# A change to a kernel

A Trainium2 kernel in Tile for eight cores. Each change is traced through the code before it is run; then its result is given, and at the end why.

## The inputs

From the reference program:

~~~python
kernel_name = 'mk_adaln_d1_jaxref_r4_c004ab'
~~~

The reference program's inputs, by name, type and shape, before any split over the cores:

~~~text
L0_attn_x: bfloat16 [16, 512, 256]
L0_attn_norm_scale: bfloat16 [256]
L0_attn_norm_bias: bfloat16 [256]
L0_attn_W_in: bfloat16 [256, 1024]
L0_attn_conv_w: bfloat16 [512, 3]
L0_attn_conv_b: bfloat16 [512]
L0_attn_W_dt: bfloat16 [512, 512]
L0_attn_b_dt: bfloat16 [512]
L0_attn_A_log: bfloat16 [512, 16]
L0_attn_D_param: bfloat16 [512]
L0_attn_W_B: bfloat16 [512, 16]
L0_attn_W_C: bfloat16 [512, 16]
L0_attn_W_out: bfloat16 [512, 256]
L0_ffn_gate_weight: bfloat16 [16, 256]
L0_ffn_e_bias: bfloat16 [16]
L0_ffn_gate_proj: bfloat16 [16, 128, 256]
L0_ffn_up_proj: bfloat16 [16, 128, 256]
L0_ffn_down_proj: bfloat16 [16, 256, 128]
L0_c: bfloat16 [16, 256]
L0_wmod: bfloat16 [256, 1536]
~~~

## The kernel

This version passes the check below. Parts that the changes do not touch are left out, as marked.

~~~python
from concourse import mybir
import concourse.bass as bass
from concourse.masks import make_identity
F32 = mybir.dt.float32
BF = mybir.dt.bfloat16
A = mybir.AluOpType
AF = mybir.ActivationFunctionType
AX = mybir.AxisListType
CORES = ("core_a", "core_b", "hbm")
NB = 2
S = 512
H = 256
D = 512
# ... lines 14 to 21 stand in the diff
    def __init__(self, *streams):
        self.streams = [[list(e) + [0.0] for e in s] for s in streams]
    def advance(self, step):
        for s in self.streams:
# ... lines 26 to 40 left out
def kernel(tc, ins, outs):
    nc = tc.nc
    with (
        tc.sbuf_pool(name="const", bufs=1) as cp,
        tc.sbuf_pool(name="batch", bufs=2) as bp,
        tc.sbuf_pool(name="work", bufs=3) as wp,
        tc.psum_pool(name="psb", bufs=2) as pb,
        tc.psum_pool(name="psy", bufs=1) as py,
        tc.psum_pool(name="psm", bufs=3) as pm,
        tc.tile_pool(name="dram", bufs=2, space=bass.MemoryType.DRAM) as dp,
        tc.manual_schedule(engines={mybir.EngineType.Activation, mybir.EngineType.DVE, mybir.EngineType.Pool, mybir.EngineType.PE, mybir.EngineType.SP}),
    ):
# ... lines 53 to 85 stand in the diff
        nc.sync.dma_start(out=wout[:], in_=ins["L0_attn_W_out"].rearrange("(k p) m -> p k m", p=128))
        gwr = cp.tile([E, H], BF, name="gwr")
        nc.sync.dma_start(out=gwr[:], in_=ins["L0_ffn_gate_weight"][:, :])
        ebias = cp.tile([128, E], BF, name="ebias")
        nc.sync.dma_start(out=ebias[:], in_=ins["L0_ffn_e_bias"][:].partition_broadcast(128))
        ident = cp.tile([128, 128], BF, name="ident")
        make_identity(nc, ident[:])
        ones = cp.tile([1, 128], BF, name="ones")
        nc.gpsimd.memset(ones[:], 1.0)
# ... lines 95 to 112 stand in the diff
        def mod_rows(b, c):
            ps = psum()
            i = 0
            for k in range(2):
                for lo in range(2):
                    nc.tensor.matmul(ps[:], scT[:, lo, b, k:k + 1].to_broadcast([128, 128]), wmod[:, k, c:c + 512], start=(i == 0), stop=(i == 3))
                    i += 1
            return ps
        def mod_a(b):
            ps = mod_rows(b, 0)
            nc.scalar.copy(rows[b][:, 0, :], ps[:, 0:H])
            nc.scalar.activation(rows[b][:, 1, :], ps[:, H:], AF.Identity, bias=1.0)
# ... lines 125 to 136 stand in the diff
                for m in range(2):
                    i = 0
                    o = (j * 2 + m) * NB
                    for k in range(2):
                        for lo in range(2):
                            nc.tensor.matmul(ps[:, o:o + NB], wmod[:, k, c + m * 128:c + (m + 1) * 128], scT[:, lo, :, k], start=(i == 0), stop=(i == 3))
                            i += 1
            nc.vector.tensor_scalar(cbT[:, 0].rearrange("p m b -> p (m b)"), ps[:, 0:2 * NB], 1.0, None, A.add)
            nc.vector.tensor_copy(cbT[:, 1].rearrange("p m b -> p (m b)"), ps[:, 2 * NB:4 * NB])
        wk = cp.tile([128, 3, 2, D], BF, name="wk")
        def conv_rows():
            cw = wp.tile([128, 3, D], BF, name="cw3", tag="gS", bufs=1)
            for j in range(3):
                ps = psum()
                nc.tensor.matmul(ps[:], ones[:], convr[:].rearrange("o (d k) -> o k d", k=3)[:, j, :], start=True, stop=True)
                nc.scalar.copy(cw[:, j, :], ps[:])
            return cw
# ... lines 154 to 217 stand in the diff
                for k in range(2):
                    nc.tensor.matmul(ps[:], wk[:, j, k, d * 128:(d + 1) * 128], st[b]["xnT"][:, k, j:j + S], start=(i == 0), stop=(i == 5))
                    i += 1
        def proj_z(b, d, ps):
            for k in range(2):
                nc.tensor.matmul(ps[:], win[:, k, D + d * 128:D + (d + 1) * 128], st[b]["xnT"][:, k, 1:S + 1], start=(k == 0), stop=(k == 1))
        def row_c(b):
            xb = st[b]["xb"]
# ... lines 226 to 236 stand in the diff
            for t in range(NT):
                for k in range(4):
                    nc.tensor.matmul(ps[:, t * N:(t + 1) * N], xb[:, k, t * 128:(t + 1) * 128], wbc[:, k, 0:N], start=(k == 0), stop=(k == 3))
            b2 = wp.tile([128, NT, N, 2], BF, name="b2", bufs=1)
            for j in range(2):
                nc.vector.tensor_copy(b2[:, :, :, j], ps[:, 0:NT * N].rearrange("p (a n) -> p a n", a=NT))
            st[b]["b2"] = b2
        def cbc_load(b, g):
            t = bp.tile([128, 4, S], BF, name=f"cbc{g}", bufs=1)
            st[b]["cbc"][g] = t
            nc.sync.dma_start(out=t[:].rearrange("p n s -> p (n s)"),
                              in_=st[b]["cd"][g * 4:(g + 1) * 4, :].rearrange("n s -> (n s)").partition_broadcast(128))
        def diag_b(b, g):
            dB = bp.tile([128, NT, 4, 128], BF, name=f"diagB{g}", bufs=1)
            st[b]["diagB"][g] = dB
            for t in range(NT):
                nc.vector.tensor_mul(
                    dB[:, t].rearrange("p n (a c) -> p n a c", c=2),
                    ident[:].rearrange("p (a c) -> p a c", c=2).unsqueeze(1).to_broadcast([128, 4, 64, 2]),
                    st[b]["b2"][:, t, g * 4:(g + 1) * 4].unsqueeze(2).to_broadcast([128, 4, 64, 2]))
        def proj_dt(b, d, ps):
            for k in range(4):
                nc.tensor.matmul(ps[:], wdt[:, k, d * 128:(d + 1) * 128], st[b]["xb"][:, k, :], start=(k == 0), stop=(k == 3))
        def make_u(b, d, eng):
            u = wp.tile([128, S], BF, name="u", tag="u", bufs=2)
            eng.tensor_mul(u[:], st[b]["dt"][d // 2][:, d % 2, :], st[b]["xb"][:, d, :])
            return u
        def flip_u(b, d, u):
            ps = psum(BF)
            for t in range(NT):
                nc.tensor.transpose(ps[:, t * 128:(t + 1) * 128], u[:, t * 128:(t + 1) * 128], ident[:])
            return ps
        def keep_u(b, d, ps):
            uT = bp.tile([128, NT, 128], BF, name=f"uT{d}")
            nc.vector.tensor_copy(uT[:].rearrange("p a d -> p (a d)"), ps[:, 0:512])
            st[b]["uT"][d] = uT
# ... lines 273 to 329 stand in the diff
            prev = None
            for d in range(4):
                for f, dst, kw in ((proj_x, xb, dict(bias=vf[:, 0, d:d + 1])), (proj_z, zs, {})):
                    ps = psum()
                    f(b, d, ps)
                    if prev:
                        prev()
                    prev = lambda dst=dst, ps=ps, kw=kw, d=d: nc.scalar.activation(dst[:, d, :], ps[:], AF.Identity, **kw)
# ... lines 338 to 346 stand in the diff
            row_b(b)
            yield
        def project_next_dt(b):
            dt = [bp.tile([128, 2, S], F32, name="dt", bufs=3) for _ in range(2)]
            st[b]["dt"] = dt
            prev = None
            for d in range(4):
                ps = psum()
                proj_dt(b, d, ps)
                if prev:
                    prev()
                prev = lambda ps=ps, d=d: nc.scalar.activation(dt[d // 2][:, d % 2, :], ps[:], AF.Identity, bias=vf[:, 1, d:d + 1])
                yield
            prev()
            yield
# ... lines 362 to 379 stand in the diff
                self.s, self.d, self.q = s, d, q
                self.G = 1024 // self.L
                self.nt = self.L // 128
                self.n0 = self.G * q
                self.end = q == N // self.G - 1
                self.last = self.t0 + self.L == S
            def drive(self):
                L, t0, d, S_ = self.L, self.t0, self.d, st[self.b]
# ... lines 388 to 391 left out
                        nc.tensor.matmul(bps[:, j * L + t * 128:j * L + (t + 1) * 128], S_["uT"][d][:, t0 // 128 + t, :],
                                         S_["diagB"][n // 4][:, t0 // 128 + t, n % 4, :],
                                         start=(t0 == 0 or (j * L + t * 128) % 512 == 0), stop=(t0 == 0))
# ... lines 395 to 398 left out
            def decay(self, i):
                L, t0, d = self.L, self.t0, self.d
                self.a = a = abuf[i % len(abuf)]
                if L < self.prev_L:
                    nc.gpsimd.memset(a[:].rearrange("p (g l) -> p g l", l=L)[:, :, 0:1], 0.0)
                for j in range(self.G):
                    n = self.n0 + j
                    nc.scalar.activation(a[:, j * L + 1:(j + 1) * L], st[self.b]["dt"][d // 2][:, d % 2, t0 + 1:t0 + L], AF.Exp, scale=an[:, d, n:n + 1])
            def scan(self):
                self.hs = wp.tile([128, 1024], BF, name="hs")
                nc.vector.tensor_tensor_scan(self.hs[:], self.a[:], self.bps[:], 0.0, A.mult, A.add)
# ... lines 410 to 423 stand in the diff
            def gather(self):
                L, t0, d, S_ = self.L, self.t0, self.d, st[self.b]
                if self.q == 0:
                    ypsum[0] = py.tile([128, 512], F32, name="yp")
                    nc.tensor.matmul(ypsum[0][:, 0:L], diagD[:, d, :], S_["xb"][:, d, t0:t0 + L], start=True, stop=False)
                y = ypsum[0]
                for j in range(self.G):
                    nc.tensor.matmul(y[:, 0:L], ident[:], self.hc[:, j, :], start=False, stop=(self.end and j == self.G - 1))
                if self.end:
                    nc.vector.tensor_mul(S_["zs"][:, d, t0:t0 + L], y[:, 0:L], S_["zs"][:, d, t0:t0 + L])
        ypsum = [None]
        def scans(sides):
            steps = [Step(s, d, q) for s, (b, t0, L) in enumerate(SEGS) for d in range(4) for q in range(N * L // 1024)]
# ... lines 437 to 455 stand in the diff
        gT = cp.tile([128, 2, E, 128], BF, name="gT")
        upT = cp.tile([128, 2, E, 128], BF, name="upT")
        dnT = cp.tile([128, E, H], BF, name="dnT")
        def weights():
            ps = psum(BF)
            for k in range(2):
                nc.tensor.transpose(ps[:, k * E:(k + 1) * E], gwr[:, k * 128:(k + 1) * 128], ident[0:E, 0:E])
# ... lines 463 to 475 left out
            for g in range(4):
                raw = wp.tile([128, 2, 4, 128], BF, name="raw", tag="scr", bufs=1)
                for k in range(2):
                    nc.sync.dma_start(out=raw[:, k], in_=ins["L0_ffn_down_proj"][g * 4:(g + 1) * 4, k * 128:(k + 1) * 128, :].rearrange("e p i -> p e i"))
                ps = psum(BF)
                for e in range(4):
                    for k in range(2):
                        nc.tensor.transpose(ps[:, e * 256 + k * 128:e * 256 + (k + 1) * 128], raw[:, k, e, :], ident[:])
# ... lines 484 to 498 stand in the diff
            ch = wp.tile([128, nt, E], F32, name="ch", bufs=1)
            nc.vector.tensor_add(ch[:], sc[:], ebias[:].unsqueeze(1).to_broadcast([128, nt, E]))
            c4 = ch[:].rearrange("p t (g j) -> p (t g) j", j=4)
            hi = wp.tile([128, nt * 4, 2], F32, name="hi", bufs=1)
            lo = wp.tile([128, nt * 4, 2], F32, name="lo", bufs=1)
            nc.vector.tensor_tensor(hi[:], c4[:, :, 0:2], c4[:, :, 2:4], A.max)
            nc.vector.tensor_tensor(lo[:], c4[:, :, 0:2], c4[:, :, 2:4], A.min)
            t1 = wp.tile([128, 3, nt * 4], F32, name="t1", bufs=1)
            nc.vector.tensor_tensor(t1[:, 0, :], hi[:, :, 0], hi[:, :, 1], A.max)
# ... lines 508 to 531 stand in the diff
            den = wp.tile([128, nt], F32, name="den", bufs=1)
            nc.vector.tensor_reduce(den[:], w[:], AX.X, A.add)
            nc.vector.tensor_scalar(den[:], den[:], 1e-20, None, A.add)
# ... lines 535 to 612 stand in the diff
                (recv,) = cc.sems
# ... lines 614 to 655 stand in the diff
~~~

## The check

Each version is built for the chip and then run in the instruction-level simulator with its race detector on. The run must end, and the outputs must be finite and agree with the reference within bounds. A version can fail by a data race, a semaphore race, a deadlock, NaN or inf, wrong values, a read of memory that it has not written, or a refusal by the build. The simulator fills memory that was never written with NaN and refuses most reads of bytes that still belong to an earlier tile. Tile gives a tile its slot at its first write; tiles of one tag take their slots in the order in which the code first writes them, while other ready work may be reordered; a deadlock over slots is found when the kernel is built.

## Change 1, to the kernel above

~~~diff
--- before.py
+++ after.py
@@ -14,8 +14,9 @@
 N = 16
 E = 16
 NT = S // 128
+LAG = 3
 BIG = 3.0e38
-SEGS = [(0, 0, 512), (1, 0, 256), (1, 256, 256)]
+SEGS = [(0, 0, 512), (1, 0, 256), (1, 256, 128), (1, 384, 128)]
 def input_shard_spec():
     return {"L0_attn_x": (CORES, None, None), "L0_c": (CORES, None)}
 class Streams:
@@ -53,33 +54,33 @@
         def psum(dtype=F32):
             return pm.tile([128, 512 if dtype == F32 else 1024], dtype, name="mm")
         xs = [bp.tile([128, NT, H], BF, name="xt") for _ in range(NB)]
-        for b in range(NB):
-            nc.sync.dma_start(out=xs[b][:], in_=ins["L0_attn_x"][b].rearrange("(a p) h -> p a h", p=128))
-            if b == 0:
-                cT = cp.tile([128, NB, 2], BF, name="cT")
-                for bb in range(NB):
-                    nc.sync.dma_start(out=cT[:, bb, :], in_=ins["L0_c"][bb].rearrange("(k p) -> p k", p=128))
-                wmod = wp.tile([128, 2, 6 * H], BF, name="wmod", tag="scr", bufs=1)
-                wm = ins["L0_wmod"].rearrange("(k p) m -> p k m", p=128)
-                nc.sync.dma_start(out=wmod[:, :, 0:512], in_=wm[:, :, 0:512])
-                win = cp.tile([128, 2, 2 * D], BF, name="win")
-                wi = ins["L0_attn_W_in"].rearrange("(k p) m -> p k m", p=128)
-                nc.sync.dma_start(out=win[:, :, 0:D], in_=wi[:, :, 0:D])
-                convr = cp.tile([1, D * 3], BF, name="convr")
-                nc.sync.dma_start(out=convr[:], in_=ins["L0_attn_conv_w"][:, :].rearrange("d k -> (d k)").unsqueeze(0))
-                vecs = cp.tile([128, 3, 4], BF, name="vecs")
-                nsb = cp.tile([128, 2, 2], BF, name="nsb")
-                for i, k in enumerate(("L0_attn_norm_scale", "L0_attn_norm_bias")):
-                    nc.sync.dma_start(out=nsb[:, i, :], in_=ins[k].rearrange("(k p) -> p k", p=128))
-                for i, k in enumerate(("L0_attn_conv_b", "L0_attn_b_dt", "L0_attn_D_param")):
-                    nc.sync.dma_start(out=vecs[:, i, :], in_=ins[k].rearrange("(k p) -> p k", p=128))
+        cT = cp.tile([128, NB, 2], BF, name="cT")
+        for bb in range(NB):
+            nc.sync.dma_start(out=cT[:, bb, :], in_=ins["L0_c"][bb].rearrange("(k p) -> p k", p=128))
+        for i in range(2):
+            nc.sync.dma_start(out=xs[0][:, 2 * i:2 * i + 2], in_=ins["L0_attn_x"][0, i * 256:(i + 1) * 256].rearrange("(a p) h -> p a h", p=128))
+        convr = cp.tile([1, D * 3], BF, name="convr")
+        nc.sync.dma_start(out=convr[:], in_=ins["L0_attn_conv_w"][:, :].rearrange("d k -> (d k)").unsqueeze(0))
+        wmod = wp.tile([128, 2, 6 * H], BF, name="wmod", tag="scr", bufs=1)
+        wm = ins["L0_wmod"].rearrange("(k p) m -> p k m", p=128)
+        nc.sync.dma_start(out=wmod[:, :, 0:512], in_=wm[:, :, 0:512])
+        win = cp.tile([128, 2, 2 * D], BF, name="win")
+        wi = ins["L0_attn_W_in"].rearrange("(k p) m -> p k m", p=128)
+        nc.sync.dma_start(out=win[:, :, 0:D], in_=wi[:, :, 0:D])
+        vecs = cp.tile([128, 3, 4], BF, name="vecs")
+        nsb = cp.tile([128, 2, 2], BF, name="nsb")
+        for i, k in enumerate(("L0_attn_norm_scale", "L0_attn_norm_bias")):
+            nc.sync.dma_start(out=nsb[:, i, :], in_=ins[k].rearrange("(k p) -> p k", p=128))
+        for i, k in enumerate(("L0_attn_conv_b", "L0_attn_b_dt", "L0_attn_D_param")):
+            nc.sync.dma_start(out=vecs[:, i, :], in_=ins[k].rearrange("(k p) -> p k", p=128))
+        wdt = cp.tile([128, 4, D], BF, name="wdt")
+        nc.sync.dma_start(out=wdt[:], in_=ins["L0_attn_W_dt"].rearrange("(k p) m -> p k m", p=128))
         wbc = cp.tile([128, 4, 2 * N], BF, name="wbc")
         nc.sync.dma_start(out=wbc[:, :, 0:N], in_=ins["L0_attn_W_B"].rearrange("(k p) m -> p k m", p=128))
         nc.sync.dma_start(out=wbc[:, :, N:], in_=ins["L0_attn_W_C"].rearrange("(k p) m -> p k m", p=128))
-        wdt = cp.tile([128, 4, D], BF, name="wdt")
-        nc.sync.dma_start(out=wdt[:], in_=ins["L0_attn_W_dt"].rearrange("(k p) m -> p k m", p=128))
         alog = cp.tile([128, 4, N], BF, name="alog")
         nc.sync.dma_start(out=alog[:], in_=ins["L0_attn_A_log"].rearrange("(k p) n -> p k n", p=128))
+        nc.sync.dma_start(out=xs[1][:], in_=ins["L0_attn_x"][1].rearrange("(a p) h -> p a h", p=128))
         nc.sync.dma_start(out=win[:, :, D:], in_=wi[:, :, D:])
         nc.sync.dma_start(out=wmod[:, :, 512:], in_=wm[:, :, 512:])
         wout = cp.tile([128, 4, H], BF, name="wout")
@@ -95,18 +96,21 @@
         mhalf = cp.tile([128, NT], F32, name="mhalf")
         nc.gpsimd.memset(mhalf[:], -0.5)
         nsf = cp.tile([128, 2, 2], F32, name="nsf")
-        nc.gpsimd.tensor_copy(nsf[:], nsb[:])
         vf = cp.tile([128, 3, 4], F32, name="vf")
-        nc.gpsimd.tensor_copy(vf[:], vecs[:])
+        gsp = cp.tile([128, NT, 10], F32, name="gsp")
+        nc.gpsimd.memset(gsp[:], BIG)
+        tmpp = cp.tile([128, NT, 20], F32, name="tmpp")
+        nc.gpsimd.memset(tmpp[:], BIG)
         abuf = [cp.tile([128, 1024], F32, name=f"abuf{i}") for i in range(4)]
         first = cp.tile([128, 4, N], F32, name="first")
         fix = cp.tile([128, 4, N], BF, name="fix")
         carry = cp.tile([128, 4, N], F32, name="carry")
         scf = cp.tile([128, NB, 2], F32, name="scf")
-        nc.scalar.activation(scf[:], cT[:], AF.Silu)
         scT = cp.tile([128, 2, NB, 2], BF, name="scT")
-        nc.vector.tensor_copy(scT[:, 0], scf[:])
-        nc.vector.tensor_sub(scT[:, 1], scf[:], scT[:, 0])
+        def warm_up(n):
+            ps = psum()
+            for _ in range(n):
+                nc.tensor.matmul(ps[:].rearrange("p (a c) -> p a c", a=4), ident[:], ident[:].unsqueeze(1).to_broadcast([128, 4, 128]), start=True, stop=True)
         rows = [cp.tile([128, 2, H], BF, name=f"rows{b}") for b in range(NB)]
         gate = [cp.tile([128, 2, H], BF, name=f"gate{b}") for b in range(NB)]
         cbT = cp.tile([128, 2, 2, NB], F32, name="cbT")
@@ -125,12 +129,15 @@
         def mod_gates(b):
             for j, c in enumerate((512, 1024)):
                 ps = mod_rows(b, c)
+                yield
                 src = ps[:, 0:H] if j == 0 else ps[:, H:]
-                sm = wp.tile([128, 2, H], F32, name="sm", tag="y", bufs=1)
+                sm = wp.tile([128, 2, H], F32, name="sm", tag="uc", bufs=1)
                 nc.scalar.activation(sm[:, 0, :], src, AF.Abs)
                 nc.vector.tensor_scalar(sm[:, 1, :], src, 0.0, 2.0, A.is_ge, A.mult)
+                yield
                 nc.vector.tensor_scalar(sm[:, 0, :], sm[:, 0, :], 0.25, None, A.max)
                 nc.vector.scalar_tensor_tensor(gate[b][:, j, :], sm[:, 1, :], -1.0, sm[:, 0, :], A.add, A.mult)
+                yield
         def mod_cols():
             ps = psum()
             for j, c in enumerate((4 * H, 3 * H)):
@@ -154,64 +161,67 @@
         def conv_weights(cw):
             for j in range(3):
                 nc.vector.tensor_mul(wk[:, j], win[:, :, 0:D], cw[:, j, :].unsqueeze(1).to_broadcast([128, 2, D]))
-        def rstd_of(mv, n):
-            rstd = wp.tile([128, NT], F32, name="rstd")
-            nc.vector.tensor_scalar(rstd[:, 0:n], mv[:, 0:n, 1], 1e-5, None, A.add)
-            nc.gpsimd.tensor_tensor(rstd[:, 0:n], rstd[:, 0:n], mhalf[:, 0:n], A.pow)
-            return rstd
         def stats(src_tiles):
             n = len(src_tiles)
             st = wp.tile([128, NT, 6], F32, name="st")
             mv = wp.tile([128, NT, 2], F32, name="mv")
+            rstd = wp.tile([128, NT], F32, name="rstd")
             for t, ap in enumerate(src_tiles):
                 nc.vector.bn_stats(st[:, t, :], ap)
+            for t in range(n):
                 nc.vector.bn_aggr(mv[:, t, :], st[:, t, :])
-            return mv, rstd_of(mv, n)
-        def norm_in(b):
+            nc.vector.tensor_scalar(rstd[:, 0:n], mv[:, 0:n, 1], 1e-5, None, A.add)
+            nc.gpsimd.tensor_tensor(rstd[:, 0:n], rstd[:, 0:n], mhalf[:, 0:n], A.pow)
+            return mv, rstd
+        def normed(dst, src, mv, rstd, t):
+            nc.vector.tensor_scalar(dst, src, mv[:, t, 0:1], rstd[:, t:t + 1], A.subtract, A.mult)
+        def norms(b):
             S_ = st[b]
-            S_["mv"] = [stats([xs[b][:, 2 * g + t, :] for t in range(2)]) for g in range(2)]
-            S_["xh"] = []
+            mvs = []
             for g in range(2):
-                mv, rstd = S_["mv"][g]
-                xh = wp.tile([128, 2, H], BF, name="xh", tag="u", bufs=2)
-                for t in range(2):
-                    nc.vector.tensor_scalar(xh[:, t, :], xs[b][:, 2 * g + t, :], mv[:, t, 0:1], rstd[:, t:t + 1], A.subtract, A.mult)
-                S_["xh"].append(xh)
-        def norm_mid(b):
-            S_ = st[b]
+                mvs.append(stats([xs[b][:, 2 * g + t, :] for t in range(2)]))
+                yield
             hb = bp.tile([128, NT, H], BF, name="hb")
             xnT = bp.tile([128, 2, S + 2], BF, name="xnT")
             S_.update(hb=hb, xnT=xnT)
+            xh = []
+            for g in range(2):
+                x = wp.tile([128, 2, H], BF, name="xh", tag="u", bufs=2)
+                xh.append(x)
+                for t in range(2):
+                    normed(x[:, t, :], xs[b][:, 2 * g + t, :], *mvs[g], t)
+                yield
+            mvs = []
             nc.gpsimd.memset(xnT[:, :, 0:1], 0.0)
             nc.gpsimd.memset(xnT[:, :, S + 1:S + 2], 0.0)
-            S_["mv"] = []
             for g in range(2):
-                xh = S_["xh"][g]
-                nc.vector.tensor_mul(xh[:], xh[:], rows[b][:, 1:2, :].to_broadcast([128, 2, H]))
-                nc.vector.tensor_add(hb[:, 2 * g:2 * g + 2], xh[:], rows[b][:, 0:1, :].to_broadcast([128, 2, H]))
-                S_["mv"].append(stats([hb[:, 2 * g + t, :] for t in range(2)]))
-                yield
-        def norm_out(b):
-            S_ = st[b]
+                nc.vector.tensor_mul(xh[g][:], xh[g][:], rows[b][:, 1:2, :].to_broadcast([128, 2, H]))
+            for g in range(2):
+                nc.vector.tensor_add(hb[:, 2 * g:2 * g + 2], xh[g][:], rows[b][:, 0:1, :].to_broadcast([128, 2, H]))
+            yield
+            for g in range(2):
+                mvs.append(stats([hb[:, 2 * g + t, :] for t in range(2)]))
+                yield
             ps = psum(BF)
             for g in range(2):
-                mv, rstd = S_["mv"][g]
                 xn = wp.tile([128, 2, H], BF, name="xn", tag="xn", bufs=2)
                 for t in range(2):
-                    nc.vector.tensor_scalar(xn[:, t, :], S_["hb"][:, 2 * g + t, :], mv[:, t, 0:1], rstd[:, t:t + 1], A.subtract, A.mult)
-                for k in range(2):
-                    for t in range(2):
+                    normed(xn[:, t, :], hb[:, 2 * g + t, :], *mvs[g], t)
+                    for k in range(2):
                         c = k * 512 + g * 256 + t * 128
                         nc.tensor.transpose(ps[:, c:c + 128], xn[:, t, k * 128:(k + 1) * 128], ident[:])
                 yield
-            nc.scalar.activation(S_["xnT"][:, 0, 1:1 + S], ps[:, 0:S], AF.Identity, bias=nsf[:, 1, 0:1], scale=nsf[:, 0, 0:1])
-            nc.vector.tensor_scalar(S_["xnT"][:, 1, 1:1 + S], ps[:, S:2 * S], nsf[:, 0, 1:2], nsf[:, 1, 1:2], A.mult, A.add)
+            nc.scalar.activation(xnT[:, 0, 1:1 + S], ps[:, 0:S], AF.Identity, bias=nsf[:, 1, 0:1], scale=nsf[:, 0, 0:1])
+            nc.vector.tensor_scalar(xnT[:, 1, 1:1 + S], ps[:, S:2 * S], nsf[:, 0, 1:2], nsf[:, 1, 1:2], A.mult, A.add)
             yield
         def gate_h(b):
-            nc.gpsimd.tensor_mul(st[b]["hb"][:], st[b]["hb"][:], gate[b][:, 0:1, :].to_broadcast([128, NT, H]))
             wo = bp.tile([128, 4, H], BF, name="wo")
-            nc.gpsimd.tensor_mul(wo[:], wout[:], gate[b][:, 0:1, :].to_broadcast([128, 4, H]))
             st[b]["wo"] = wo
+            for h in range(4):
+                dst, src = (st[b]["hb"], st[b]["hb"]) if h < 2 else (wo, wout)
+                r = slice(2 * (h % 2), 2 * (h % 2) + 2)
+                nc.gpsimd.tensor_mul(dst[:, r], src[:, r], gate[b][:, 0:1, :].to_broadcast([128, 2, H]))
+                yield
         def proj_x(b, d, ps):
             i = 0
             for j in range(3):
@@ -226,11 +236,11 @@
             ps = psum()
             for k in range(4):
                 nc.tensor.matmul(ps[0:N, :], wbc[:, k, N:], xb[:, k, :], start=(k == 0), stop=(k == 3))
-            crow = wp.tile([N, S], BF, name="crow", bufs=1)
+            crow = wp.tile([N, S], BF, name="crow", tag="row", bufs=1)
             nc.vector.tensor_copy(crow[:], ps[0:N, :])
             cd = dp.tile([N, S], BF, name="cd")
             nc.sync.dma_start(out=cd[:], in_=crow[:])
-            st[b].update(cbc=[None] * 4, diagB=[None] * 4, cd=cd)
+            st[b]["cd"] = cd
         def row_b(b):
             xb = st[b]["xb"]
             ps = psum()
@@ -273,57 +283,71 @@
         def begin(b):
             xb = bp.tile([128, 4, S], BF, name="xb")
             zs = bp.tile([128, 4, S], BF, name="zs")
-            st[b].update(xb=xb, zs=zs, uT=[None] * 4)
+            st[b].update(xb=xb, zs=zs, uT=[None] * 4, cbc=[None] * 4, diagB=[None] * 4)
         def project_first(b):
             begin(b)
-            xb, zs = st[b]["xb"], st[b]["zs"]
+            xb = st[b]["xb"]
             dt = [bp.tile([128, 2, S], F32, name="dt", bufs=3) for _ in range(2)]
             st[b]["dt"] = dt
             for d in range(4):
                 ps = psum()
                 proj_x(b, d, ps)
                 nc.scalar.activation(xb[:, d, :], ps[:], AF.Silu, bias=vf[:, 0, d:d + 1])
-            zp = []
-            for d in range(2):
+            ps = psum()
+            proj_dt(b, 0, ps)
+            nc.scalar.activation(dt[0][:, 0, :], ps[:], AF.Softplus, bias=vf[:, 1, 0:1])
+            row_b(b)
+            diag_b(b, 0)
+            u = make_u(b, 0, nc.vector)
+            row_c(b)
+            keep_u(b, 0, flip_u(b, 0, u))
+            cbc_load(b, 0)
+        def project_first_rest(b):
+            xb, zs, dt = st[b]["xb"], st[b]["zs"], st[b]["dt"]
+            prev = None
+            for d in range(1, 4):
+                ps = psum()
+                proj_dt(b, d, ps)
+                if prev:
+                    prev()
+                prev = lambda ps=ps, d=d: nc.scalar.activation(dt[d // 2][:, d % 2, :], ps[:], AF.Identity, bias=vf[:, 1, d:d + 1])
+                diag_b(b, d)
+                cbc_load(b, d)
+                yield
+            prev()
+            yield
+            for d in range(1, 4):
+                nc.scalar.activation(dt[d // 2][:, d % 2, :], dt[d // 2][:, d % 2, :], AF.Softplus)
+            yield
+            u = make_u(b, 1, nc.vector)
+            yield
+            ps = flip_u(b, 1, u)
+            yield
+            keep_u(b, 1, ps)
+            yield
+            for d in range(2, 4):
+                u = make_u(b, d, nc.vector)
+                yield
+                ps = flip_u(b, d, u)
+                yield
+                keep_u(b, d, ps)
+                yield
+        def project_z(b):
+            zs = st[b]["zs"]
+            prev = None
+            for d in range(4):
                 ps = psum()
                 proj_z(b, d, ps)
-                nc.scalar.activation(zs[:, d, :], ps[:], AF.Silu)
-            row_c(b)
-            for d in range(2, 4):
-                ps = psum()
-                proj_z(b, d, ps)
-                nc.scalar.activation(zs[:, d, :], ps[:], AF.Silu)
-            pss = []
-            for d in range(3):
-                ps = psum()
-                proj_dt(b, d, ps)
-                pss.append(ps)
-            us = []
-            for d in range(2):
-                nc.scalar.activation(dt[d // 2][:, d % 2, :], pss[d][:], AF.Softplus, bias=vf[:, 1, d:d + 1])
-                us.append(make_u(b, d, nc.vector))
-            row_b(b)
-            ps = psum()
-            proj_dt(b, 3, ps)
-            pss.append(ps)
-            for d in range(2, 4):
-                nc.scalar.activation(dt[d // 2][:, d % 2, :], pss[d][:], AF.Softplus, bias=vf[:, 1, d:d + 1])
-            keep_u(b, 0, flip_u(b, 0, us[0]))
-            diag_b(b, 0)
-            keep_u(b, 1, flip_u(b, 1, us[1]))
-            for g in range(4):
-                cbc_load(b, g)
-        def project_first_rest(b):
-            for g in range(1, 4):
-                diag_b(b, g)
-                yield
-            for d in range(2, 4):
-                u = make_u(b, d, nc.gpsimd)
-                yield
-                ps = flip_u(b, d, u)
-                yield
-                keep_u(b, d, ps)
-                yield
+                if prev:
+                    prev()
+                prev = lambda ps=ps, d=d: nc.scalar.copy(zs[:, d, :], ps[:])
+                yield
+            prev()
+            yield
+        def silus(*tiles):
+            for t in tiles:
+                for g in range(2):
+                    nc.scalar.activation(t[:, 2 * g:2 * g + 2, :], t[:, 2 * g:2 * g + 2, :], AF.Silu)
         def project_next(b):
             begin(b)
             xb, zs = st[b]["xb"], st[b]["zs"]
@@ -338,9 +362,7 @@
                     yield
             prev()
             yield
-            for t in (xb, zs):
-                for g in range(2):
-                    nc.scalar.activation(t[:, 2 * g:2 * g + 2, :], t[:, 2 * g:2 * g + 2, :], AF.Silu)
+            silus(xb, zs)
             yield
             row_c(b)
             yield
@@ -362,18 +384,13 @@
             for g in range(2):
                 nc.scalar.activation(dt[g][:], dt[g][:], AF.Softplus)
             yield
-            q = []
             for d in range(4):
-                q.append(make_u(b, d, nc.gpsimd))
-                if d:
-                    ps = flip_u(b, d - 1, q[d - 1])
-                yield
-                if d:
-                    keep_u(b, d - 1, ps)
-            ps = flip_u(b, 3, q[3])
-            yield
-            keep_u(b, 3, ps)
-            yield
+                u = make_u(b, d, nc.gpsimd)
+                yield
+                ps = flip_u(b, d, u)
+                yield
+                keep_u(b, d, ps)
+                yield
         class Step:
             def __init__(self, s, d, q):
                 self.b, self.t0, self.L = SEGS[s]
@@ -410,14 +427,17 @@
             def weigh(self):
                 G, L, n0 = self.G, self.L, self.n0
                 h3 = self.hs[:].rearrange("p (g l) -> p g l", l=L)
-                self.hc = wp.tile([128, G, L], BF, name="hc")
-                nc.gpsimd.tensor_mul(self.hc[:], h3, st[self.b]["cbc"][n0 // 4][:, n0 % 4:n0 % 4 + G, self.t0:self.t0 + L])
+                self.hc = wp.tile([128, G, L], BF, name="hc", bufs=4)
+                for j in range(0, G, 4):
+                    m, n = min(G, 4), n0 + j
+                    nc.gpsimd.tensor_mul(self.hc[:, j:j + m], h3[:, j:j + m], st[self.b]["cbc"][n // 4][:, n % 4:n % 4 + m, self.t0:self.t0 + L])
                 if not self.last:
                     nc.gpsimd.tensor_copy(carry[:, self.d, n0:n0 + G], h3[:, :, L - 1])
                     if self.end:
                         d, t1 = self.d, self.t0 + L
                         nc.scalar.activation(first[:, d, :], an[:, d, :], AF.Exp, scale=st[self.b]["dt"][d // 2][:, d % 2, t1:t1 + 1])
-                        nc.gpsimd.tensor_mul(fix[:, d, :], first[:, d, :], carry[:, d, :])
+                if not self.last and self.end:
+                    nc.gpsimd.tensor_mul(fix[:, self.d, :], first[:, self.d, :], carry[:, self.d, :])
                 if self.last and self.b + 1 < NB and self.d == 3 and (n0 + G) % 4 == 0:
                     diag_b(self.b + 1, n0 // 4)
                     cbc_load(self.b + 1, n0 // 4)
@@ -437,19 +457,20 @@
             total = len(steps)
             for i, x in enumerate(steps):
                 x.prev_L = steps[i - len(abuf)].L if i >= len(abuf) else 1 << 30
+            ahead = 3
             steps[0].drive()
-            for i in range(2):
+            for i in range(ahead):
                 steps[i].decay(i)
-            for i in range(total + 2):
+            for i in range(total + LAG):
                 if i + 1 < total:
                     steps[i + 1].drive()
-                if i + 2 < total:
-                    steps[i + 2].decay(i + 2)
+                if i + ahead < total:
+                    steps[i + ahead].decay(i + ahead)
                 if i < total:
                     steps[i].scan()
                     steps[i].weigh()
-                if i >= 2:
-                    steps[i - 2].gather()
+                if i >= LAG:
+                    steps[i - LAG].gather()
                 sides.advance(i)
             sides.finish()
         gwT = cp.tile([128, 2, E], BF, name="gwT")
@@ -484,15 +505,51 @@
                 yield
                 nc.scalar.copy(dnT[:, g * 4:(g + 1) * 4, :].rearrange("p e h -> p (e h)"), ps[:])
                 yield
-        def route(h2T, nt):
-            L = nt * 128
-            ps = psum()
-            for t in range(nt):
+        def front(b, t0, L, final):
+            nt = L // 128
+            g, wo, hb = st[b]["zs"], st[b]["wo"], st[b]["hb"]
+            x1 = wp.tile([128, nt, H], BF, name="x1", tag="x1", bufs=1)
+            h2T = bp.tile([128, 2, L], BF, name="h2T", tag="h2T", bufs=1)
+            fr = dict(x1=x1, h2T=h2T, t0=t0)
+            lp = psum()
+            def half(q):
+                m = min(2, nt - 2 * q)
+                ps = psum()
+                for t in range(m):
+                    tt = t0 // 128 + 2 * q + t
+                    o = ps[:, t * H:(t + 1) * H]
+                    nc.tensor.matmul(o, ident[:], xs[b][:, tt, :], start=True, stop=False)
+                    nc.tensor.matmul(o, ident[:], hb[:, tt, :], start=False, stop=False)
+                    for k in range(4):
+                        nc.tensor.matmul(o, g[:, k, tt * 128:(tt + 1) * 128], wo[:, k, :], start=False, stop=(k == 3))
+                yield
+                nc.scalar.copy(x1[:, 2 * q:2 * q + m, :].rearrange("p a h -> p (a h)"), ps[:, 0:m * H])
+                yield
+                mv, rstd = stats([x1[:, 2 * q + t, :] for t in range(m)])
+                yield
+                h2 = wp.tile([128, m, H], BF, name="h2", tag="xn", bufs=2)
+                for t in range(m):
+                    normed(h2[:, t, :], x1[:, 2 * q + t, :], mv, rstd, t)
+                yield
+                ps = psum(BF)
+                w = m * 128
                 for k in range(2):
-                    nc.tensor.matmul(ps[:, t * E:(t + 1) * E], h2T[:, k, t * 128:(t + 1) * 128], gwT[:, k, :], start=(k == 0), stop=(k == 1))
-            yield
+                    for t in range(m):
+                        nc.tensor.transpose(ps[:, k * w + t * 128:k * w + (t + 1) * 128], h2[:, t, k * 128:(k + 1) * 128], ident[:])
+                yield
+                for k in range(2):
+                    nc.vector.tensor_scalar(h2T[:, k, q * 256:q * 256 + w], ps[:, k * w:(k + 1) * w], cbT[:, 0, k, b:b + 1], cbT[:, 1, k, b:b + 1], A.mult, A.add)
+                yield
+                for t in range(2 * q, 2 * q + m):
+                    for k in range(2):
+                        nc.tensor.matmul(lp[:, t * E:(t + 1) * E], h2T[:, k, t * 128:(t + 1) * 128], gwT[:, k, :], start=(k == 0), stop=(k == 1))
+                yield
+            for q in range((nt + 1) // 2):
+                yield from half(q)
             sc = wp.tile([128, nt, E], F32, name="sc", bufs=1)
-            nc.scalar.activation(sc[:].rearrange("p t e -> p (t e)"), ps[:, 0:nt * E], AF.Exp, scale=-1.0)
+            nc.scalar.activation(sc[:].rearrange("p t e -> p (t e)"), lp[:, 0:nt * E], AF.Exp, scale=-1.0)
+            if final:
+                silu_table()
             yield
             nc.vector.tensor_scalar(sc[:], sc[:], 1.0, None, A.add)
             nc.vector.reciprocal(sc[:], sc[:])
@@ -508,24 +565,25 @@
             nc.vector.tensor_tensor(t1[:, 1, :], hi[:, :, 0], hi[:, :, 1], A.min)
             nc.vector.tensor_tensor(t1[:, 2, :], lo[:, :, 0], lo[:, :, 1], A.max)
             nc.vector.tensor_tensor(t1[:, 1, :], t1[:, 1, :], t1[:, 2, :], A.max)
-            gs = wp.tile([128, nt, 10], F32, name="gs", bufs=1)
-            nc.gpsimd.memset(gs[:, :, 4:10], BIG)
-            nc.vector.tensor_add(gs[:, :, 0:4], t1[:, 0, :].rearrange("p (t g) -> p t g", g=4),
+            yield
+            gs, tmp = gsp, tmpp
+            nc.vector.tensor_add(gs[:, 0:nt, 0:4], t1[:, 0, :].rearrange("p (t g) -> p t g", g=4),
                                  t1[:, 1, :].rearrange("p (t g) -> p t g", g=4))
             m8 = wp.tile([128, nt, 8], F32, name="m8", bufs=1)
             rep = wp.tile([128, nt, 20], F32, name="rep", bufs=1)
-            tmp = wp.tile([128, nt, 20], F32, name="tmp", bufs=1)
-            nc.gpsimd.memset(tmp[:, :, 16:20], BIG)
             for t in range(nt):
                 nc.vector.max(m8[:, t, :], gs[:, t, :])
+            for t in range(nt):
                 nc.vector.match_replace(rep[:, t, 0:10], m8[:, t, :], gs[:, t, :], -BIG)
             gm = wp.tile([128, nt, 4], F32, name="gm", bufs=1)
             nc.vector.tensor_scalar(gm[:], rep[:, :, 0:4], -BIG, None, A.is_equal)
-            nc.vector.tensor_mul(tmp[:, :, 0:16].rearrange("p t (g j) -> p t g j", j=4),
+            nc.vector.tensor_mul(tmp[:, 0:nt, 0:16].rearrange("p t (g j) -> p t g j", j=4),
                                  ch[:].rearrange("p t (g j) -> p t g j", j=4),
                                  gm[:].unsqueeze(3).to_broadcast([128, nt, 4, 4]))
+            yield
             for t in range(nt):
                 nc.vector.max(m8[:, t, :], tmp[:, t, :])
+            for t in range(nt):
                 nc.vector.match_replace(rep[:, t, :], m8[:, t, :], tmp[:, t, :], -BIG)
             w = wp.tile([128, nt, E], F32, name="w", bufs=1)
             nc.vector.scalar_tensor_tensor(w[:], rep[:, :, 0:16], -BIG, sc[:], A.is_equal, A.mult)
@@ -535,78 +593,63 @@
             nc.vector.reciprocal(den[:], den[:])
             cw = wp.tile([128, nt, E], BF, name="cw", bufs=1)
             nc.vector.tensor_mul(cw[:], w[:], den[:].unsqueeze(2).to_broadcast([128, nt, E]))
+            yield
             ps = psum(BF)
             for t in range(nt):
                 nc.tensor.transpose(ps[0:E, t * 128:(t + 1) * 128], cw[:, t, :], ident[:])
-            cwT = wp.tile([E, L], BF, name="cwT", bufs=1)
+            yield
+            cwT = wp.tile([E, L], BF, name="cwT", tag="row", bufs=1)
             nc.vector.tensor_copy(cwT[:], ps[0:E, 0:L])
             cwd = dp.tile([E, L], BF, name="cwd")
             nc.sync.dma_start(out=cwd[:], in_=cwT[:])
+            fr["cwd"] = cwd
+            yield
+            return fr
+        def silu_table():
+            nc.scalar.activation(scf[:, 0, 0:1], mhalf[:, 0:1], AF.Silu)
+        def experts(b, fr, o0, L, final):
+            nt = L // 128
+            x1, h2T = fr["x1"], fr["h2T"]
             cwb = bp.tile([128, E, L], BF, name="cwb", bufs=1)
-            nc.sync.dma_start(out=cwb[:].rearrange("p e l -> p (e l)"), in_=cwd[:].rearrange("e l -> (e l)").partition_broadcast(128))
-            yield
-            return cwb
-        def tail(b, t0, L, final):
-            nt = L // 128
-            g, wo, hb = st[b]["zs"], st[b]["wo"], st[b]["hb"]
-            x1 = wp.tile([128, nt, H], BF, name="x1", bufs=1)
-            h2T = bp.tile([128, 2, L], BF, name="h2T", bufs=1)
-            ps = psum()
-            for t in range(nt):
-                tt = t0 // 128 + t
-                o = ps[:, t * H:(t + 1) * H]
-                nc.tensor.matmul(o, ident[:], xs[b][:, tt, :], start=True, stop=False)
-                nc.tensor.matmul(o, ident[:], hb[:, tt, :], start=False, stop=False)
-                for k in range(4):
-                    nc.tensor.matmul(o, g[:, k, tt * 128:(tt + 1) * 128], wo[:, k, :], start=False, stop=(k == 3))
-            yield
-            nc.scalar.copy(x1[:].rearrange("p a h -> p (a h)"), ps[:, 0:nt * H])
-            yield
-            mv, rstd = stats([x1[:, t, :] for t in range(nt)])
-            yield
-            h2 = wp.tile([128, nt, H], BF, name="h2", tag="xn", bufs=2)
-            for t in range(nt):
-                nc.vector.tensor_scalar(h2[:, t, :], x1[:, t, :], mv[:, t, 0:1], rstd[:, t:t + 1], A.subtract, A.mult)
-            ps = psum(BF)
-            for k in range(2):
-                for t in range(nt):
-                    nc.tensor.transpose(ps[:, k * L + t * 128:k * L + (t + 1) * 128], h2[:, t, k * 128:(k + 1) * 128], ident[:])
-            yield
-            for k in range(2):
-                nc.vector.tensor_scalar(h2T[:, k, :], ps[:, k * L:(k + 1) * L], cbT[:, 0, k, b:b + 1], cbT[:, 1, k, b:b + 1], A.mult, A.add)
-            yield
-            cwb = yield from route(h2T, nt)
-            gS = wp.tile([128, E, L], BF, name="gS", bufs=1)
-            uc = wp.tile([128, E, L], BF, name="uc", bufs=1)
-            c = 512 // L
+            nc.sync.dma_start(out=cwb[:], in_=fr["cwd"][:, o0:o0 + L].partition_broadcast(128))
+            gS = wp.tile([128, E, L], BF, name="gS", tag="gS", bufs=1)
+            uc = wp.tile([128, E, L], BF, name="uc", tag="uc", bufs=1)
+            c = 256 // L
+            prev = None
+            flat = lambda t, e: t[:, e:e + c, :].rearrange("p e l -> p (e l)")
             for e in range(0, E, c):
-                pg, pu = psum(), psum()
-                for o, wT in ((pg, gT), (pu, upT)):
+                ps = psum()
+                for i, wT in enumerate((gT, upT)):
                     for j in range(c):
                         for k in range(2):
-                            nc.tensor.matmul(o[:, j * L:(j + 1) * L], wT[:, k, e + j, :], h2T[:, k, :], start=(k == 0), stop=(k == 1))
-                yield
-                gv, uv = gS[:, e:e + c, :].rearrange("p e l -> p (e l)"), uc[:, e:e + c, :].rearrange("p e l -> p (e l)")
-                nc.scalar.activation(gv, pg[:], AF.Silu if final else AF.Identity)
-                nc.vector.tensor_mul(uv, gv if final else cwb[:, e:e + c, :].rearrange("p e l -> p (e l)"), pu[:])
-                yield
-            c = 1024 // L
+                            nc.tensor.matmul(ps[:, i * 256 + j * L:i * 256 + (j + 1) * L], wT[:, k, e + j, :], h2T[:, k, o0:o0 + L], start=(k == 0), stop=(k == 1))
+                if prev:
+                    prev()
+                def prev(e=e, ps=ps):
+                    nc.scalar.activation(flat(gS, e), ps[:, 0:256], AF.Silu if final else AF.Identity)
+                    nc.vector.tensor_mul(flat(uc, e), flat(gS if final else cwb, e), ps[:, 256:512])
+                if (e // c) % 2:
+                    yield
+            prev()
+            yield
+            w = 1024 // L
             if not final:
-                for e in range(0, E, c):
-                    nc.scalar.activation(gS[:, e:e + c, :], gS[:, e:e + c, :], AF.Silu)
-                yield
-            for e in range(0, E, c):
-                (nc.vector if final else nc.gpsimd).tensor_mul(uc[:, e:e + c, :], uc[:, e:e + c, :], (cwb if final else gS)[:, e:e + c, :])
-                yield
+                for e in range(0, E, w):
+                    nc.scalar.activation(gS[:, e:e + w, :], gS[:, e:e + w, :], AF.Silu)
+                yield
+            for e in range(0, E, w):
+                (nc.vector if final else nc.gpsimd).tensor_mul(uc[:, e:e + w, :], uc[:, e:e + w, :], (cwb if final else gS)[:, e:e + w, :])
+                yield
+            yield
             x2 = wp.tile([128, nt, H], BF, name="x2", bufs=1)
             ps = psum()
             for t in range(nt):
                 for e in range(E):
                     nc.tensor.matmul(ps[:, t * H:(t + 1) * H], uc[:, e, t * 128:(t + 1) * 128], dnT[:, e, :], start=(e == 0), stop=(e == E - 1))
                 yield
-            y = wp.tile([128, nt, H], F32, name="y", tag="y", bufs=1)
-            nc.vector.tensor_mul(y[:], ps[:, 0:nt * H].rearrange("p (a h) -> p a h", a=nt), gate[b][:, 1:2, :].to_broadcast([128, nt, H]))
-            (nc.vector if final else nc.gpsimd).tensor_add(x2[:], y[:], x1[:])
+            nc.vector.tensor_mul(x2[:], ps[:, 0:nt * H].rearrange("p (a h) -> p a h", a=nt), gate[b][:, 1:2, :].to_broadcast([128, nt, H]))
+            yield
+            (nc.vector if final else nc.gpsimd).tensor_add(x2[:], x2[:], x1[:, o0 // 128:o0 // 128 + nt, :])
             yield
             every = wp.tile([128, 8, nt * H], BF, name="every", tag="gS", bufs=1)
             with tc.collective(replica_groups=[list(range(8))], shared_outs=[every[:]], sems=1) as cc:
@@ -614,42 +657,58 @@
                 inc = cc.remote_dma_broadcast_einops(every[:], x2[:].rearrange("p t h -> p (t h)"), remote_sem=recv, repeat="R p f -> S p R f")
                 cc.wait_inc(recv, inc, acquire=[every[:]])
             o4 = outs[0].rearrange("(r b) (a p) h -> b p r a h", b=NB, p=128)
+            a0 = (fr["t0"] + o0) // 128
             for r in range(8):
-                nc.sync.dma_start(out=o4[b][:, r, t0 // 128:t0 // 128 + nt, :], in_=every[:, r, :].rearrange("p (a h) -> p a h", a=nt))
-            yield
+                nc.sync.dma_start(out=o4[b][:, r, a0:a0 + nt, :], in_=every[:, r, :].rearrange("p (a h) -> p a h", a=nt))
+            yield
+        def tail(b, t0, L, final):
+            fr = yield from front(b, t0, L, final)
+            for o0 in range(0, L, 256):
+                yield from experts(b, fr, o0, min(256, L - o0), final)
         st = [{}, {}]
+        warm_up(8)
+        nc.scalar.activation(scf[:], cT[:], AF.Silu)
+        na = norms(0)
+        next(na)
+        next(na)
+        nc.vector.tensor_copy(scT[:, 0], scf[:])
+        nc.vector.tensor_sub(scT[:, 1], scf[:], scT[:, 0])
         cw = conv_rows()
-        norm_in(0)
         mod_a(0)
+        nc.gpsimd.tensor_copy(nsf[:], nsb[:])
+        nc.gpsimd.tensor_copy(vf[:], vecs[:])
+        next(na)
+        next(na)
         conv_weights(cw)
         mod_a(1)
-        for _ in norm_mid(0):
+        warm_up(24)
+        for _ in na:
             pass
-        for _ in norm_out(0):
-            pass
-        an = cp.tile([128, 4, N], F32, name="an")
-        nc.scalar.activation(an[:], alog[:], AF.Exp)
-        nc.vector.tensor_scalar(an[:], an[:], -1.0, None, A.mult)
         diagD = cp.tile([128, 4, 128], BF, name="diagD")
         for k in range(4):
             nc.gpsimd.tensor_scalar(diagD[:, k, :], ident[:], vf[:, 2, k:k + 1], 1.0, A.mult, A.mult)
         for t in abuf:
             nc.gpsimd.memset(t[:].rearrange("p (g l) -> p g l", l=512)[:, :, 0:1], 0.0)
-        norm_in(1)
-        for _ in norm_mid(1):
-            pass
+        nb = norms(1)
+        for _ in range(7):
+            next(nb)
         project_first(0)
+        an = cp.tile([128, 4, N], F32, name="an")
+        nc.scalar.activation(an[:], alog[:], AF.Exp)
+        nc.gpsimd.tensor_scalar(an[:], an[:], -1.0, 1.0, A.mult, A.mult)
         def mods():
             for b in range(NB):
-                mod_gates(b)
-                yield
-                gate_h(b)
-                yield
+                yield from mod_gates(b)
+                yield from gate_h(b)
             mod_cols()
             yield
+        def window():
+            silus(st[0]["zs"])
+            yield
         scans(Streams(
-            [(project_first_rest(0), 0, 1.0), (norm_out(1), 0, 2.0), (project_next(1), 0, 2.0), (project_next_dt(1), 16, 1.5)],
-            [(mods(), 2, 0.5), (weights(), 10, 1.5)],
-            [(tail(0, 0, 256, False), 33, 2.0), (tail(0, 256, 256, False), 33, 2.0), (tail(1, 0, 256, False), 50, 2.2),
-             (tail(1, 256, 256, True), 66, 1.0)],
+            [(project_first_rest(0), 0, 1.4), (mods(), 16, 1.0)],
+            [(project_z(0), 0, 1.0), (window(), 5, 1.0), (nb, 5, 1.0), (project_next(1), 9, 1.34), (project_next_dt(1), 18, 1.6)],
+            [(weights(), 6, 1.0)],
+            [(tail(0, 0, 512, False), 35, 3.2), (tail(1, 0, 256, False), 51, 3.0), (tail(1, 256, 128, False), 59, 3.0),
+             (tail(1, 384, 128, True), 67, 1.0)],
         ))
~~~

### Trace

1. The diff, in order.
 - LAG = 3; SEGS splits batch 1 into 256, 128, 128.
 - Loads are reordered, x[0] comes in two halves, `wmod` stays in pool wp under `tag="scr", bufs=1`.
 - `gsp`, `tmpp` are constant tiles memset to BIG; `warm_up` writes an "mm" PSUM tile.
 - `mod_gates` becomes a generator; `sm` moves from tag "y" to "uc".
 - `stats`, `normed`, `norms` replace four functions (tags "u", "xn"); `gate_h` works in four pieces.
 - `crow` and `cwT` share tag "row", bufs=1; `cbc`, `diagB` lists move to `begin`.
 - `project_first` is split into it, `project_first_rest` and `project_z`; `silus` is added.
 - `weigh` multiplies in groups of 4, `hc` has 4 bufs; decay runs 3 ahead, gather 3 behind.
 - `front`/`experts` replace `tail`/`route`; one PSUM bank holds gate and up.
 - The prologue and the `Streams` table change: mods from step 16 at 1.0, weights from 6 at 1.0.

2. Step counts. Steps per segment are 4·16·L/1024: 32, 16, 8, 8, so 64 in all. Batch 0's last gather is step 31 at i=34; `tail(0, ...)` starts at 35. Step 47 is gathered at 50 (start 51), 55 at 58 (start 59), 63 at 66 (start 67, run by `finish`). Each tail follows its gathers.

3. G=8 steps (L=128): does `weigh` index past a cbc tile of 4? `for j in range(0, G, 4)` with m=4 reads `cbc[n // 4][:, 0:4, ...]`; n0=8 uses tiles 2 and 3. For L=512, G=2, m=2, n%4 is 0 or 2. In range.

4. Is `st[1]["b2"]` written before `diag_b(1, 0)` at i=25? `project_next(1)` starts at 9 at 1.34 and has 12 yields, so it ends around 18. `begin(1)` no longer loses lists to `row_c`, which now sets only `cd`. Written in time.

5. Prologue reads. `na` is advanced twice, then `scT` is written, then `mod_a(0)` fills `rows[0]`; two further advances write `xh`; the fifth reads `rows[0]`. `nsf`, `vf` are copied before the final part of `na`. `mod_a(1)` precedes `nb`. Each read has a writer ahead of it.

6. Experts' PSUM: L=256 gives c=1, gate at columns 0:256, up at 256:512 of one bank. The up group's start clears the bank's written bits, as the Trainium skill's PSUM page states, but the gate group has already taken k=1 and adds nothing later. The data stay. The vector multiply has one PSUM input. Closed.

7. `gsp`: columns 4:10 keep BIG, columns 0:4 are rewritten per front, `match_replace` writes `rep`. Nothing corrupts the constants.

8. `cbT` is written by `mod_cols`, read in `half` on its sixth advance. `mods` has 6+4 yields per batch, so `mod_cols` falls on advance 21. With one advance per step from 16, that is i=36. The tail makes 3 advances at 35 and reaches its sixth at 36; stream 0 is listed first in `for s in self.streams`. It fits, narrowly, on the natural reading of the partly omitted `advance`.

9. Slots of tag "scr". Holder one is `wmod = wp.tile([128, 2, 6 * H], BF, name="wmod", tag="scr", bufs=1)`, first written by the early DMA. Its readers are `mod_a`, and, through `mods()`, `mod_rows(b, 512)`, `mod_rows(b, 1024)` and `mod_cols`. Holder two is in `weights`: `raw = wp.tile([128, 2, 4, 128], BF, name="raw", tag="scr", bufs=1)`. With one slot, raw's DMA can begin only when `wmod` has had its last read.

10. Question: is `wmod`'s last read still ahead of the first `raw` in code order? Before the change mods had 5 advances at 0.5 from step 2, so `mod_cols` came at about i=10 or 11, and weights, behind mods in one list, could start at 10 at the earliest. Weights thus reached raw about when `wmod` was finished. Now mods starts at 16: `mod_rows(0, 512)` at 16, `mod_rows(0, 1024)` at 19, `mod_rows(1, 512)` at 26, `mod_rows(1, 1024)` at 29, `mod_cols` at 36. Weights starts at 6, one advance per step.

11. When does weights reach the printed `raw`? Lines 463 to 475 are left out. The printed down-projection group of 4 experts fills one 1024-column BF PSUM tile and takes two yields, 8 yields in all. `gT` and `upT` at that grouping would take 2·4·2 = 16 advances, plus a few for `gwT`, so raw comes near i=24. Only at 30 or more advances in the left-out lines would it come after 36. That count is not printed, which leaves some doubt.

12. Follow raw at about i=24. `nc.tensor.transpose(..., raw[:, k, e, :], ident[:])` is placed on TensorE before `mod_rows(1, 512)` (i=26) and `mod_cols` (i=36). The transpose waits for raw's DMA; the DMA waits for the "scr" slot; the slot waits for `mod_cols` matmuls; those stand behind the transpose in `manual_schedule`, which names PE. That is a cycle.

13. Could reordering break it? The transposes write an "mm" tile and the later mod matmuls write later "mm" tiles; tiles of one tag are first written in code order. So `mod_rows(1, ...)` cannot write before weights' tile is first written, and that needs raw. The cycle stands without assuming strict PE order.

14. Remaining tags. `sm` in "uc" is last used in `mod_gates(1)` around i=31, ahead of `uc` at about 42. "row": both `crow` uses end by 19, ahead of `cwT`. "gS": cw3, gS, every follow in sequence. `lp` is held over a half while other streams are nearly finished; with three "mm" slots this leaves two.

15. Weighing: the arithmetic, indices and first writes examined hold. The outstanding fault is the single "scr" slot: weights now overtakes mods, so raw waits on `wmod` readers ordered behind raw's own consumers. The forecast is a deadlock over slots found at build, with the left-out yield count as the remaining uncertainty.

Verdict before the run: it deadlocks (chance of passing: 17 in 100).

### Result

The version deadlocked.

~~~text
concourse.bass_interp.DeadlockException: Deadlock detected!
Tile raw_716 (needed by I-717, InstDMACopy from kernel.py::489) is waiting for a slot of tag 'scr' of pool 'work' (bufs=1); all of that tag's slots are held by wmod_125.
If the tiles on a line above must be live at the same time, raise bufs= for their tag or give some of them another tag.
Core 0, ins I-719, InstMatmult from kernel.py::493 deadlocked waiting for instruction I-717, InstDMACopy from kernel.py::489 to complete in instruction I-719
Core 0, ins I-720, InstMatmult from kernel.py::493 deadlocked waiting for instruction I-717, InstDMACopy from kernel.py::489 to complete in instruction I-720
Core 0, ins I-720, InstMatmult from kernel.py::493 deadlocked waiting for instruction I-719, InstMatmult from kernel.py::493 to start in instruction I-720
Core 0, ins I-721, InstMatmult from kernel.py::493 deadlocked waiting for instruction I-720, InstMatmult from kernel.py::493 to start in instruction I-721
Core 0, ins I-722, InstMatmult from kernel.py::493 deadlocked waiting for instruction I-721, InstMatmult from concourse/kernel
~~~

## Trying a fix

Steps 9 to 13 found it: raw_716, whose DMA at line 489 lies in the left-out part of weights, needs the "scr" slot held by wmod_125. I-719 waits for I-717; the message is cut. A repair must part wmod from raw; the idle 8192-byte cwb slot holds its 6144 bytes.

~~~diff
--- before.py
+++ after.py
@@ -62,5 +62,5 @@
         convr = cp.tile([1, D * 3], BF, name="convr")
         nc.sync.dma_start(out=convr[:], in_=ins["L0_attn_conv_w"][:, :].rearrange("d k -> (d k)").unsqueeze(0))
-        wmod = wp.tile([128, 2, 6 * H], BF, name="wmod", tag="scr", bufs=1)
+        wmod = bp.tile([128, 2, 6 * H], BF, name="wmod", tag="cwb", bufs=1)
         wm = ins["L0_wmod"].rearrange("(k p) m -> p k m", p=128)
         nc.sync.dma_start(out=wmod[:, :, 0:512], in_=wm[:, :, 0:512])
@@ -611,5 +611,5 @@
             nt = L // 128
             x1, h2T = fr["x1"], fr["h2T"]
-            cwb = bp.tile([128, E, L], BF, name="cwb", bufs=1)
+            cwb = bp.tile([128, E, L], BF, name="cwb", tag="cwb", bufs=1)
             nc.sync.dma_start(out=cwb[:], in_=fr["cwd"][:, o0:o0 + L].partition_broadcast(128))
             gS = wp.tile([128, E, L], BF, name="gS", tag="gS", bufs=1)
~~~

Every raw now finds "scr" free of wmod. The first cwb is written only after the whole front of tail 0, near i=41, while mod_cols reads wmod last near i=36, so the new sharing has no cycle. The space total does not grow. What remains is the narrow order of mod_cols before the first cbT read, the "mm" slots beside lp, and faults that the deadlock hid. Chance of passing: 76 in 100.

The patched version passed the check.

The run confirms that parting `wmod` from `raw` removes the deadlock and that the outputs pass; it was not run on a chip. The patch cures the fault for the check and keeps the new schedule. It gives up only `cwb`'s independence: its first load now waits for `mod_cols`. Parting the two tiles is not the only possible repair, though the try says that a repair must do so: putting `mods()` and `weights()` back into one list of the `Streams` table, `mods()` first as in the original, is another place to mend. The steps near 41 and 36 rest on the partly left-out `advance`.

## Why change 1 failed

The rule, from the message and the pool code: with one slot, every reader of the first tile must be able to run without waiting, through engine order or another tile's slot, for anything that needs the second tile. The original kernel was protected by `[(mods(), 2, 0.5), (weights(), 10, 1.5)]`, one list with `mods` first. The change puts the two into separate lists and starts `weights` at 6 and `mods` at 16. That a list runs its entries one after another is inferred, since that part of `advance` is left out.

On a chip. The build stops while the instructions are being ordered, so no program exists and nothing reaches a chip.

The trace in hindsight. The forecast was right, and for the real cause. Steps 9, 10 and 12 decided it.

Step 10's arithmetic for the changed kernel (16, 19, 26, 29, 36) recounts correctly.

Steps 9, 11 and 12 followed the wrong `raw`, the printed one, and step 11's 16 advances for `gT` and `upT` are a guess. The hunk header `@@ -484,15 +505,51 @@` puts the printed DMA and transpose at lines 500 and 504 of the changed file, while the message names 489 and 493, which fall in the left-out lines (484 to 496 after the change). An earlier tile named `raw`, in that part of `weights`, asked for the slot first, so i=24, which step 12 repeats, is not when the blocked request was issued. The cycle is the same, and the result settles the doubt: a `raw` did come before `wmod`'s last reader.

Step 8's narrow margin rests on the omitted `advance`. The patched version leaves the `Streams` table as it was and passed, so that order of `mod_cols` before the first `cbT` read did no harm in the check. No second fault showed.

To carry over. When a change moves generators between side streams or alters their start and rate, list the tiles that share a `bufs=1` tag and count advances to check that no reader of the first tile is placed where it must wait for the second tile, either behind one of its consumers on a manually ordered engine or behind the first write of another tag's tile that needs it. Issuing every reader of the first tile before the first write of the second is one way, as long as no such reader waits, through another tile's slot, for anything that needs the second tile.
